# A change to a kernel

A Trainium2 kernel in raw Bass. Each change is traced through the code before it is run; then its result is given, and at the end why.

## The inputs

From the reference program:

~~~python
kernel_name = 'mk_gnn_ffn_d1_gnn_r16_8f972c'
~~~

The reference program's inputs, by name, type and shape:

~~~text
x: float32 [1250, 256]
src: int32 [40000]
dst: int32 [40000]
L0_gnn_W_l: float32 [256, 256]
L0_gnn_W_r: float32 [256, 256]
L0_gnn_att: float32 [4, 64]
L0_gnn_bias: float32 [256]
L0_gnn_gamma: float32 [256]
L0_gnn_beta: float32 [256]
L0_ffn_Wr: float32 [256, 64]
L0_ffn_br: float32 [64]
L0_ffn_W1: float32 [64, 256, 512]
L0_ffn_b1: float32 [64, 512]
L0_ffn_W2: float32 [64, 512, 256]
L0_ffn_b2: float32 [64, 256]
~~~

## The kernel

This version passes the check below. Parts that the changes do not touch are left out, as marked.

~~~python
from contextlib import ExitStack
import numpy as np
import concourse.bass as bass
from concourse import mybir
ALU = mybir.AluOpType
ACT = mybir.ActivationFunctionType
AX_X = mybir.AxisListType.X
F32 = mybir.dt.float32
BF16 = mybir.dt.bfloat16
I32 = mybir.dt.int32
P = 128
N, D = 1250, 256
# ... lines 13 to 15 left out
DX = HEADS * HX
NW = -(-N // P)
NREM = N - (NW - 1) * P
NPAD = NW * P
TILES = -(-E // P)
U = 3
B = 27
NI = -(-(TILES + NW - 1) // B) * B
NB, GPB = NI // B, B // U
BJ = B + 1
RB = HEADS * BJ
CH = 3
# ... lines 28 to 37 left out
MG, TS, LS = 6, 8, 3
# ... lines 39 to 42 left out
NE, HID, TOPK = 64, 512, 2
KC, HC = D // P, HID // P
CAP = 96
RING = 16
RG, GS, AHEAD = 26, 8, 3
# ... lines 48 to 50 left out
CG = 3
CHUNKS, RC = STEPS // CG, 2
assert STEPS % CG == 0 and RG - LAG <= GS and LAG >= 2 * GPB + LEAD
# ... lines 54 to 59 stand in the diff
    def __call__(self, ins):
        ins.then_inc(self.sem, 1)
        self.n += 1
        return self.n
    def then(self, ins):
        self(ins)
        self.eng.wait_ge(self.sem, self.n)
def col(ap, *sizes):
    shape = list(ap.shape)
    for s in sizes:
        ap = ap.unsqueeze(len(shape))
        shape.append(s)
    return ap.broadcast_to(shape)
def load_weights(eng, W1, W2, w1, w2, w_in, q, e):
    eng.dma_start(w1[q][:, :, :], W1[bass.ds(e, 1), :, :].rearrange("e (p c) n -> (e p) c n", c=KC)).then_inc(w_in[q], 16)
# ... lines 75 to 81 stand in the diff
                  .broadcast_to([P, n * P])).then_inc(rel_in[c % RC], 16)
def gather_group(nc, G, xl_tab, srcI, gathered, g):
    for u in range(U):
        nc.gpsimd.indirect_dma_start(out=G[:, g % RG, u * DX:(u + 1) * DX], out_offset=None, in_=xl_tab,
                                     in_offset=bass.IndirectOffsetOnAxis(ap=srcI[:, g * U + u:g * U + u + 1], axis=0)
# ... lines 87 to 90 left out
def gnn_moe(nc, x, src, dst, Wl, Wr, att, bias, gamma, beta, Rw, Rb, W1, b1, W2, b2, out):
    with ExitStack() as ctx:
        def sb(name, shape, dt=F32):
            return ctx.enter_context(nc.sbuf_tensor(name, shape, dt))
        def dram(name, shape, dt=F32):
            return nc.dram_tensor(name, shape, dt, kind="Internal").ap()
        def sem(name):
            return ctx.enter_context(nc.semaphore(name))
        srcp = dram("srcp", [ROWS, P], I32)
        dstp = dram("dstp", [ROWS, P], I32)
        xl_tab = dram("xl_tab", [NPAD, DX])
        rel_d = dram("rel_d", [NI, P], BF16)
# ... lines 103 to 110 stand in the diff
        xs = sb("xs", [P, NW, D])
# ... lines 112 to 118 stand in the diff
            def gsb(name, shape, dt=F32):
                return graph.enter_context(nc.sbuf_tensor(name, shape, dt))
            wrow = gsb("wrow", [1, STEPS + LAG, WPAD], I32)
            wblk = gsb("wblk", [1, -(-NB // 4) * 4], I32)
            xr3 = gsb("xr3", [P, NW * 3 * DX], BF16)
            attb = gsb("attb", [P, DX])
            identb = gsb("identb", [P, P], BF16)
# ... lines 126 to 132 stand in the diff
            M = gsb("M", [P, RM, U * P])
            msg = gsb("msg", [P, RA, U * D])
            marks = G[0:1, RG - MG:RG, :].rearrange("o g f -> o (g f)")
            edges = msg[0:CI, :, :].rearrange("p r f -> p (r f)")
            valid, gd, cut = (edges[:, k * CH * P:(k + 1) * CH * P].rearrange("p (c e) -> p c e", c=CH) for k in range(3))
            ends_out = sem("ends_out")
            node_phase(nc, locals())
            agg = sums.enter_context(nc.psum_tensor("agg", [P, NW * D], F32))
            graph_phase(nc, locals())
# ... lines 142 to 158 stand in the diff
         "x src dst Wl Wr att bias gamma beta srcp dstp xl_tab rel_d ends_d ident identb prow iota32 "
         "xs xn xr3 attb bg srcI wrow wblk G M gathered relb rel_in valid gd ends_out zslot zset").split())
    with ExitStack() as ctx:
        def sb(name, shape, dt=F32):
            return ctx.enter_context(nc.sbuf_tensor(name, shape, dt))
        def sem(name):
            return ctx.enter_context(nc.semaphore(name))
        spare = G[:, AHEAD:RG - MG, :].rearrange("p g f -> p (g f)")
        held = M[:, :, :].rearrange("p r f -> p (r f)")
        used = {}
        def inside(of, rows, *sizes):
            first, n = used.get(of, 0), int(np.prod(sizes))
# ... lines 171 to 177 left out
        before = inside("G", P, CH, NI)
# ... lines 179 to 189 left out
        pcol_i = sb("pcol_i", [P, CH], I32)
# ... lines 191 to 195 left out
        mv = sb("mv", [P, NW, 2])
        std = sb("std", [P, NW])
        rstd = sb("rstd", [P, NW])
# ... lines 199 to 202 left out
        psT = ctx.enter_context(nc.psum_tensor("psT", [P, 2, 512], F32))
        psX = ctx.enter_context(nc.psum_tensor("psX", [P, 2, 2, 512], F32))
# ... lines 205 to 207 left out
        x_in, w_in, c_in, pad_set, src_tab, dst_tab, last_in, src_in, dst_in, xl_out = map(sem, (
            "x_in", "w_in", "c_in", "pad_set", "src_tab", "dst_tab", "last_in", "src_in", "dst_in", "xl_out"))
# ... lines 210 to 217 left out
        block = ctx.enter_context(nc.Block())
# ... lines 219 to 223 left out
        def _(sp):
            sp.dma_start(xs[:, 0:NW - 1, :], x[0:(NW - 1) * P, :].rearrange("(w p) f -> p w f", p=P)).then_inc(x_in, 16)
            sp.wait_ge(zeroed, 1)
            sp.dma_start(xs[0:NREM, NW - 1, :], x[(NW - 1) * P:N, :]).then_inc(x_in, 16)
            for j, W in enumerate((Wl, Wr)):
                for c in range(KC):
                    sp.dma_start(by_head(Wlr[:, c, j, :])[:, :, 0:HD],
                                 W[c * P:(c + 1) * P, :].rearrange("p (h d) -> p h d", d=HD)).then_inc(w_in, 16)
            table = xl_tab.rearrange("(w p) f -> p w f", p=P)
            for i in range(NW // 2):
                sp.wait_ge(xlr_sb, i + 1)
                sp.dma_start(table[:, 2 * i:2 * i + 2, :], xlr[:, 2 * i:2 * i + 2, 0, :]).then_inc(xl_out, 16)
            sp.wait_ge(rel16_set, 1)
            sp.dma_start(rel_d.rearrange("(c k) e -> k c e", c=CH), rel16[:, :, :]).then_inc(rel_out, 16)
            sp.wait_ge(gd_set, 1)
            for k, e in enumerate((0, P - 1)):
                sp.dma_start(ends_d[k, k:k + NI].rearrange("(c p) -> p c", c=CH), gd[:, :, e],
                             allow_slow_non_contiguous=True).then_inc(ends_out, 16)
            sp.wait_ge(rel_out, 16)
            for c in range(RC):
                load_rel(sp, rel_d, relb, rel_in, c)
        @block.scalar
        def _(act):
# ... lines 247 to 253 left out
            for c in range(CH):
                n = min(P, TILES - c * P)
                act.dma_start(lastd[0:n, c:c + 1], dstp[c * P:c * P + n, P - 1:P],
                              allow_slow_non_contiguous=True).then_inc(last_in, 16)
            act.wait_ge(zeroed, 3)
            act.dma_start(by_head(attb[:, :])[:, :, 0:HD], att.unsqueeze(0).broadcast_to([P, HEADS, HD])).then_inc(c_in, 16)
            for i, a in enumerate((bias, gamma, beta)):
                act.dma_start(bg[:, i, :], a.unsqueeze(0).broadcast_to([P, D])).then_inc(c_in, 16)
            act.wait_ge(var_set, 1)
            nc.scalar.activation(std[:, :], rstd[:, :], ACT.Sqrt).then_inc(rooted, 1)
            for i in range(NW // 2):
                act.wait_ge(xT_ps, i + 1)
                nc.scalar.copy(xnT[:, :, 2 * i * P:(2 * i + 2) * P].rearrange("p c (w q) -> p w c q", q=P),
                               psT[:, i % 2, :].rearrange("p (w c q) -> p w c q", w=2, c=KC)).then_inc(xT_sb, 1)
            for j in range(2):
                for i in range(NW // 2):
                    n = j * (NW // 2) + i
                    act.wait_ge(proj, n + 1)
                    nc.scalar.copy(xlr[:, 2 * i:2 * i + 2, j, :], psX[:, n % 2, :, 0:DX]).then_inc(xlr_sb, 1)
# ... lines 273 to 277 left out
        def _(g):
            nc.gpsimd.memset(pad[:, 0, :], NPAD - 1).then_inc(pad_set, 1)
            nc.gpsimd.memset(pad[:, 1, :], 0).then_inc(pad_set, 1)
            nc.gpsimd.iota(iotai[:, :], pattern=[[1, NI]], base=0, channel_multiplier=0).then_inc(iotas, 1)
            nc.gpsimd.iota(kcol_i[:, :], pattern=[[CI, CH]], base=0, channel_multiplier=1).then_inc(iotas, 1)
            nc.gpsimd.iota(pcol_i[:, :], pattern=[[P, CH]], base=0, channel_multiplier=1).then_inc(iotas, 1)
            nc.gpsimd.memset(ident[:, :], 0.0).then_inc(consts, 1)
# ... lines 285 to 291 stand in the diff
                for c in range(CH):
                    nc.gpsimd.indirect_dma_start(out=to[:, c, :], out_offset=None, in_=tab,
                                                 in_offset=bass.IndirectOffsetOnAxis(ap=tcol_i[:, c:c + 1], axis=0)
                                                 ).then_inc(done, 16)
            g.wait_ge(srcI_set, 1)
            g.wait_ge(xl_out, 16 * (NW // 2))
            for r in range(AHEAD):
                gather_group(nc, G, xl_tab, srcI, gathered, r)
        @block.tensor
        def _(pe):
# ... lines 302 to 341 left out
        def _(dve):
            c = Chain(dve, dv)
            nc.vector.memset(xs[:, NW - 1, :], 0.0).then_inc(zeroed, 1)
            nc.vector.memset(lastd[:, :], 1 << 20).then_inc(zeroed, 1)
            c(nc.vector.memset(ones[:, :], 1.0))
            nc.vector.memset(by_head(attb[:, :])[:, :, HD:HX], 1.0).then_inc(zeroed, 1)
            dve.wait_ge(iotas, 3)
# ... lines 349 to 355 stand in the diff
            dve.wait_ge(consts, 2)
            c(nc.vector.tensor_copy(identb[:, :], ident[:, :]))
# ... lines 358 to 365 left out
            dve.sem_inc(before_set, 1)
            dve.wait_ge(x_in, 32)
# ... lines 368 to 373 left out
            nc.vector.tensor_scalar(rstd[:, :], mv[:, :, 1], LN_EPS, None, ALU.add).then_inc(var_set, 1)
            dve.wait_ge(c_in, 64)
            dve.wait_ge(w_in, 64)
# ... lines 377 to 420 left out
            for i in range(NW // 2):
# ... lines 422 to 424 left out
                c.then(V.tensor_tensor(rem[:, 2 * i:2 * i + 2, :], xr, part[0], ALU.subtract))
                c.then(V.tensor_copy(part[1], rem[:, 2 * i:2 * i + 2, :]))
                c(V.tensor_tensor(part[2], rem[:, 2 * i:2 * i + 2, :], part[1], ALU.subtract))
# ... lines 428 to 436 stand in the diff
        def sem(name):
            return ctx.enter_context(nc.semaphore(name))
        MT = [sb(f"MT{r}", [P, U * P], BF16) for r in range(RT)]
        L = [sb(f"L{r}", [P, U * DX]) for r in range(RL)]
        S = sb("S", [P, 2, HEADS, BJ])
# ... lines 442 to 444 left out
        X = sb("X", [RB, P])
# ... lines 446 to 460 left out
        one = sb("one", [RB, P])
        psE = ctx.enter_context(nc.psum_tensor("psE", [P, 2, 512], F32))
# ... lines 463 to 476 left out
        block = ctx.enter_context(nc.Block())
# ... lines 478 to 492 left out
        def _(sp):
# ... lines 494 to 496 left out
            sp.wait_ge(ends_out, 32)
            sp.wait_ge(marked, 2)
            for k in range(2):
                sp.dma_start(marks[:, k * (NI + 2):k * (NI + 2) + NI], ends_d[k:k + 1, k:k + NI]).then_inc(ends_in, 16)
# ... lines 501 to 505 left out
            sp.dma_start(tab_d[:, 0:1, :].rearrange("b o m -> o b m"), lead[:, :].unsqueeze(1).broadcast_to([1, NB, TAB])).then_inc(tab_out, 16)
            next_rel(3)
            sp.wait_ge(rows_set, 4)
            sp.dma_start(thr_d.unsqueeze(0), thr4).then_inc(marks_out, 16)
            sp.wait_ge(tab_out, 16 * (NB + 1))
            def mark(at, first, row):
                to = tab_d[:, first:first + row.shape[-1], at:at + 1].rearrange("b j o -> o b j")
                sp.dma_start(to, row, allow_slow_non_contiguous=True).then_inc(marks_out, 16)
            for first, last, before, after in ((T_PEN, T_PEN + P, linkpen[:, 0, :], linkpen[:, 1, :]), (T_GO, T_GO + P, link[:, 0:NI], linkb)):
                mark(first, 1, by_block(before))
                mark(last, 1, by_block(after))
                mark(last, 0, by_block(before)[:, :, 0:1])
            next_rel(4)
# ... lines 519 to 525 stand in the diff
                    next_rel(c)
# ... lines 527 to 537 stand in the diff
            sp.wait_ge(zout, 16 * n)
        @block.gpsimd
        def _(g):
            for s in range(AHEAD, STEPS):
                if GS <= s < RG:
                    g.wait_ge(consumed, s - GS + 1)
                if s == RG - MG:
                    g.wait_ge(marks_out, 16 * 7)
                if s >= RG:
                    g.wait_ge(freed, s - RG + 2)
                gather_group(nc, G, xl_tab, srcI, gathered, s)
            nc.gpsimd.tensor_tensor(xs[:, :, :], xs[:, :, :], bg[:, 2, :].unsqueeze(1).broadcast_to([P, NW, D]), ALU.add
                                    ).then_inc(folded, 1)
            nc.gpsimd.tensor_scalar(xn[:, :, :], xn[:, :, :], -1.0, None, ALU.add).then_inc(folded, 1)
            g.wait_ge(folded, 2)
        @block.tensor
        def _(pe):
            windows = [[pe.alloc_register(f"window{k}_{u}") for u in range(WPAD)] for k in range(2)]
            def expand(s, u, w):
# ... lines 557 to 562 left out
                turned = nc.tensor.matmul(psE[:, e, DX:DX + P], mt, identb[:, :], start=True, stop=True)
# ... lines 564 to 683 left out
        def _(dve):
# ... lines 685 to 831 left out
            for s in range(STEPS + LAG):
# ... lines 833 to 857 left out
                    rescale((s - LAG) // GPB)
                if 1 <= s <= STEPS:
# ... lines 860 to 867 stand in the diff
    MORE = -(-N // CAP) - 1
    PARTS = ((0, 0, 2), (0, 2, 5), (0, 5, B1W), (1, B1W, NW))
    with ExitStack() as ctx:
        def sb(name, shape, dt=F32):
            return ctx.enter_context(nc.sbuf_tensor(name, shape, dt))
        def sem(name):
# ... lines 874 to 880 stand in the diff
        vare = sb("vare", [P, 2, NW])
        std = sb("std2", [P, 2, NW])
        rstd = sb("rstd2", [P, 2, NW])
        Rws = sb("Rws", [P, KC, NE])
# ... lines 885 to 888 left out
        topf = sb("topf", [P, TOPK, NW])
        pick = sb("pick", [P, TOPK, NW, NE])
        both = sb("both", [P, NW, NE], BF16)
        ones = sb("onesb", [P, P], BF16)
# ... lines 893 to 898 stand in the diff
        fulls = sb("fulls", [P, MORE])
        over = sb("over", [P, NE, MORE])
# ... lines 901 to 908 left out
        psT = ctx.enter_context(nc.psum_tensor("psTr", [P, 2, 512], F32))
        psK = agg[:, 0:1024].rearrange("p (j n) -> p j n", j=2)
        psL = agg[:, 1024:2048].rearrange("p (j n) -> p j n", j=2)
        psO = agg[:, 2048:2048 + P]
# ... lines 913 to 917 left out
        hT_ps, hT_sb = sem("hT_ps"), sem("hT_sb")
        lg_ps, picked, ranked, shifted, expd, slots, moved, ov_set, ov_ps = map(
            sem, ("lg_ps", "picked", "ranked", "shifted_r", "expd_r", "slots", "moved", "ov_set", "ov_ps"))
        block = ctx.enter_context(nc.Block())
        @block.sync
        def _(sp):
            sp.dma_start(Rws[:, :, :], Rw.rearrange("(c p) n -> p c n", p=P)).then_inc(rw_in, 16)
            sp.dma_start(Rbb[:, :], Rb.unsqueeze(0).broadcast_to([P, NE])).then_inc(rw_in, 16)
            sp.dma_start(b1T[:, :, :], b1.rearrange("e (p m) -> p e m", m=HC)).then_inc(rw_in, 16)
            for q in range(RING):
                load_weights(sp, W1, W2, w1, w2, w_in, q, q)
            sp.wait_ge(rw_in, 48)
        @block.scalar
        def _(act):
            for i in range(NW // 2):
                act.wait_ge(z_set, i + 1)
                nc.scalar.activation(rz[:, 2 * i:2 * i + 2, :], z[:, 2 * i:2 * i + 2, :], ACT.Relu).then_inc(relu_set, 1)
                nc.scalar.activation(ez[:, 2 * i:2 * i + 2, :], z[:, 2 * i:2 * i + 2, :], ACT.Exp).then_inc(expz, 1)
            n = 0
            for r in range(2):
                for ws in GROUPS:
                    lo, hi = ws[0], ws[-1] + 1
                    n += 1
                    act.wait_ge(vard, n)
                    nc.scalar.activation(std[:, r, lo:hi], vare[:, r, lo:hi], ACT.Sqrt).then_inc(rooted, 1)
            for w in range(NW):
                act.wait_ge(hT_ps, w + 1)
                nc.scalar.copy(hT[:, w, :], psT[:, w % 2, 0:KC * P]).then_inc(hT_sb, 1)
            act.wait_ge(shifted, 1)
            nc.scalar.activation(gates[:, :, 1], diff[:, :], ACT.Exp).then_inc(expd, 1)
        @block.gpsimd
        def _(g):
            G = nc.gpsimd
            c = Chain(g, consts)
            c(G.memset(nil[:, :], 0.0))
            c.then(G.memset(ones[:, :], 1.0))
            c(G.affine_select(out=tri[:, :], in_=ones[:, :], compare_op=ALU.is_gt, fill=0.0, base=0,
                              pattern=[[1, P]], channel_multiplier=-1))
            for i in range(NW // 2):
                two = slice(2 * i, 2 * i + 2)
                g.wait_ge(relu_set, i + 1)
                G.tensor_tensor(rz[:, two, :], rz[:, two, :], xn[:, two, :], ALU.add).then_inc(lifted, 1)
            for w in range(NW):
                for j, (bank, lo, hi) in enumerate(PARTS):
                    if w == lo:
                        g.wait_ge(slots, j + 1)
                n = P if w < NW - 1 else NREM
                for k in range(TOPK):
                    G.indirect_dma_start(out=xs_d, out_offset=bass.IndirectOffsetOnAxis(ap=slot[0:n, k, w:w + 1], axis=0),
                                         in_=h_in[0:n, w, :], in_offset=None).then_inc(moved, 16)
            g.wait_ge(moved, 16 * TOPK * NW)
# ... lines 969 to 1002 left out
        def _(dve):
# ... lines 1004 to 1029 left out
            for j, ws in enumerate(GROUPS):
# ... lines 1031 to 1037 left out
                                             op0=ALU.mult, op1=ALU.add))
                dve.wait_ge(dv, c.n)
                variances(1, xs, ws)
# ... lines 1041 to 1050 stand in the diff
                lo, hi, n = ws[0], ws[-1] + 1, len(ws)
                dve.wait_ge(lg_ps, j + 1)
                c.then(V.tensor_tensor(lg[:, lo:hi, :], psL[:, j, 0:n * NE].rearrange("p (w e) -> p w e", e=NE),
                                       Rbb[:, :].unsqueeze(1).broadcast_to([P, n, NE]), ALU.add))
                for w in ws:
                    c(V.max(top[:, w, :], lg[:, w, :]))
                for w in ws:
                    dve.wait_ge(dv, c.n - n + 1)
# ... lines 1059 to 1064 stand in the diff
                dve.wait_ge(dv, c.n)
                last = V.tensor_tensor(both[:, lo:hi, :], pick[:, 0, lo:hi, :], pick[:, 1, lo:hi, :], ALU.add)
                if hi == NW:
# ... lines 1068 to 1070 left out
            V.tensor_tensor(diff[:, :], top[:, :, 1], top[:, :, 0], ALU.subtract).then_inc(shifted, 1)
# ... lines 1072 to 1084 left out
            for bank, lo, hi in PARTS:
                n, at = hi - lo, (lo - bank * B1W) * NE
# ... lines 1087 to 1099 left out
                V.tensor_copy(slot[:, :, lo:hi], slotf[:, :, lo:hi]).then_inc(slots, 1)
            c(V.tensor_copy(nov[:, :], upto[0:1, NE:NE + 1]))
            c.then(V.tensor_scalar(past[:, :], upto[:, 1:NE + 1], prow[:, 0:1], None, ALU.is_le))
# ... lines 1103 to 1123 stand in the diff
        psY = ctx.enter_context(nc.psum_tensor("psY", [P, 2, 512], F32))
        x_in = [sem(f"xe_in{r}") for r in range(XR)]
        y_out = [sem(f"y_out{r}") for r in range(YR)]
        biased = sem("biased")
        turned = sem("turned_e")
        xT_set = sem("xT_set")
        hid_ps = sem("hid_ps")
        hraw_set = sem("hraw_set")
        hT_ps = sem("hT_ps_e")
# ... lines 1133 to 1138 stand in the diff
            sp.dma_start(X[r][:, :], xs_d[bass.ds(e * CAP, CAP), :]).then_inc(x_in[r], 16)
        LASTG = NE // RING - 1
        @block.sync
        def _(sp):
# ... lines 1143 to 1164 stand in the diff
                    step(i, r, RING)
            for r in range(RING):
                step(LASTG, r, RING - 1 - r)
        @block.tensor
        def _(pe):
            pe.sem_inc(y_ps, RING)
            pe.sem_inc(hT_ps, 2)
            def turn(grp, r):
                e, b = grp * RING + r, r % 2
                x = r % XR
# ... lines 1175 to 1181 stand in the diff
                r, grp = r % RING, grp + r // RING
                pe.wait_ge(w_in[r], grp * 32 + 32)
                pe.wait_ge(xT_set, e + 3)
                pe.wait_ge(hraw_set, e + 1)
# ... lines 1186 to 1188 left out
                last.then_inc(hid_ps, 1)
            def hturn(grp, r):
                e, b = grp * RING + r, r % 2
                pe.wait_ge(hraw_set, e + 3)
                pe.wait_ge(hid_set, e + 1)
                for m in range(HC):
                    last = nc.tensor.transpose(psT[:, b, m * CAP:(m + 1) * CAP], hraw[:, b, m::HC], ident[0:CAP, 0:CAP])
                last.then_inc(hT_ps, 1)
            def second(grp, r):
                e, b = grp * RING + r, r % 2
                pe.wait_ge(hid_set, e + 3)
                pe.wait_ge(y_set, e + 1)
# ... lines 1201 to 1203 left out
                last.then_inc(y_ps, 1)
            def step(grp, r, left):
                if left >= 2:
                    first(grp, r + 2)
                if left >= 1:
                    hturn(grp, r + 1)
                if left >= 3:
                    turn(grp, r + 3)
                second(grp, r)
            turn(0, 0)
            turn(0, 1)
            first(0, 0)
            turn(0, 2)
# ... lines 1217 to 1222 stand in the diff
            dve.sem_inc(y_set, 2)
            def hidden(grp, r):
                e, b = grp * RING + r, r % 2
                dve.wait_ge(hT_ps, e + 3)
                dve.wait_ge(y_ps, e + RING - 1)
                nc.vector.tensor_tensor(hid[:, b, :].rearrange("p (m t) -> p m t", m=HC),
                                        psT[:, b, 0:HC * CAP].rearrange("p (m t) -> p m t", m=HC),
                                        b1T[:, bass.ds(e, 1), :].rearrange("p e m -> p (e m)").unsqueeze(2).broadcast_to([P, HC, CAP]),
                                        ALU.add).then_inc(biased, 1)
                dve.wait_ge(biased, e + 1)
                nc.vector.tensor_scalar(hid[:, b, :], hid[:, b, :], 0.0, None, ALU.max).then_inc(hid_set, 1)
            def step(grp, r, left):
# ... lines 1235 to 1248 stand in the diff
            act.sem_inc(hraw_set, 2)
            def copy_x(grp, r):
                e, b = grp * RING + r, r % 2
                act.wait_ge(turned, e + 1)
                nc.scalar.copy(xT[:, b, :], psX[:, b, 0:KC * CAP]).then_inc(xT_set, 1)
            def copy_h(grp, r):
                e, b = grp * RING + r, r % 2
                act.wait_ge(hid_ps, e + 1)
                act.wait_ge(hT_ps, e + 1)
                nc.scalar.copy(hraw[:, b, :], psH[0:CAP, b, :]).then_inc(hraw_set, 1)
            def step(grp, r, left):
                e = grp * RING + r
                if left >= 2:
                    copy_h(grp, r + 2)
                if left >= 3:
                    act.wait_ge(hid_ps, e + 2)
                    copy_x(grp, r + 3)
            copy_x(0, 0)
            copy_x(0, 1)
            copy_h(0, 0)
# ... lines 1269 to 1379 stand in the diff
    import concourse.bacc as bacc
    from concourse.bass_utils import run_bass_kernel_spmd
# ... lines 1382 to 1391 left out
~~~

## The check

Each version is built for the chip and then run in the instruction-level simulator with its race detector on. The run must end, and the outputs must be finite and agree with the reference within bounds. A version can fail by a data race, a semaphore race, a deadlock, NaN or inf, wrong values, a read of memory that it has not written, or a refusal by the build. The simulator fills memory that was never written with NaN and refuses most reads of bytes that still belong to an earlier tile.

## Change 1, to the kernel above

~~~diff
--- before.py
+++ after.py
@@ -54,6 +54,7 @@
 XR, YR = RING // 2, RING // 4
 OVB = (N * TOPK) // CAP
 SLOTS = (NE + OVB) * CAP
+XW = D + 2
 class Chain:
     def __init__(self, eng, sem):
         self.eng, self.sem, self.n = eng, sem, 0
@@ -75,7 +76,7 @@
     eng.dma_start(w2[q][:, :, :], W2[bass.ds(e, 1), :, :].rearrange("e (p m) n -> (e p) m n", m=HC)).then_inc(w_in[q], 16)
 def clear(eng, of, zslot, zout, lo, n):
     eng.dma_start(of.rearrange("(b s) f -> s b f", s=CAP)[:, bass.ds(lo, n), :],
-                  zslot[:, :].unsqueeze(1).broadcast_to([CAP, n, D])).then_inc(zout, 16)
+                  zslot[:, :].unsqueeze(1).broadcast_to([CAP, n, XW])).then_inc(zout, 16)
 def load_rel(eng, rel_d, relb, rel_in, c):
     n = CG * U
     eng.dma_start(relb[:, c % RC, :], rel_d[c * n:(c + 1) * n, :].rearrange("(o u) e -> o (u e)", o=1)
@@ -103,8 +104,8 @@
         tab_d = dram("tab_d", [NB, BJ, TAB])
         ends_d = dram("ends_d", [2, NI + 1])
         thr_d = dram("thr_d", [NB, 4, BJ])
-        xs_d = dram("xs_d", [SLOTS, D])
-        ys_d = dram("ys_d", [SLOTS, D])
+        xs_d = dram("xs_d", [SLOTS, XW])
+        yk_d = dram("yk_d", [N * TOPK + CAP, D])
         ident = sb("ident", [P, P])
         prow = sb("prow", [P, 1])
         iota32 = sb("iota32", [P, P])
@@ -112,7 +113,6 @@
         xn = sb("xn", [P, NW, D])
         bg = sb("bg", [P, 3, D])
         w_in = [sem(f"w_in{q}") for q in range(RING)]
-        fetched = [sem(f"fetched{w}") for w in range(NW // 2)]
         w1, w2 = [], []
         sums = ctx.enter_context(ExitStack())
         with ExitStack() as graph:
@@ -126,7 +126,7 @@
             srcI = gsb("srcI", [P, NI], I32)
             G = gsb("G", [P, RG, U * DX])
             gathered = [sem(f"gathered{r}") for r in range(GS)]
-            zslot = gsb("zslot", [CAP, D])
+            zslot = gsb("zslot", [CAP, XW])
             zset, zout = sem("zslot_set"), sem("zslot_out")
             relb = gsb("relb", [P, RC, CG * U * P], BF16)
             rel_in = [sem(f"rel_in{c}") for c in range(RC)]
@@ -142,17 +142,16 @@
         for q in range(RING):
             w1.append(ctx.enter_context(nc.sbuf_tensor(f"w1_{q}", [P, KC, HID], F32)))
             w2.append(ctx.enter_context(nc.sbuf_tensor(f"w2_{q}", [P, HC, D], F32)))
-        h_in = sb("h_in", [P, NW, D])
+        h_in = sb("h_in", [P, NW, XW])
         gates = sb("gates", [P, NW, TOPK])
         slot = sb("slot", [P, TOPK, NW], I32)
         nov = sb("nov", [1, 1], I32)
         ovx = sb("ovx", [1, OVB], I32)
+        ovf = sb("ovf", [1, OVB])
         b1T = sb("b1T", [P, NE, HC])
         route_phase(nc, locals())
         sums.close()
         expert_phase(nc, locals())
-        overflow_phase(nc, locals())
-        combine_phase(nc, locals())
 def node_phase(nc, v):
     (x, src, dst, Wl, Wr, att, bias, gamma, beta, srcp, dstp, xl_tab, rel_d, ends_d, ident, identb, prow, iota32,
      xs, xn, xr3, attb, bg, srcI, wrow, wblk, G, M, gathered, relb, rel_in, valid, gd, ends_out, zslot, zset) = (v[k] for k in (
@@ -285,7 +284,8 @@
             g.wait_ge(consts, 1)
             nc.gpsimd.affine_select(out=ident[:, :], in_=ident[:, :], compare_op=ALU.not_equal, fill=1.0, base=0,
                                     pattern=[[-1, P]], channel_multiplier=1).then_inc(consts, 1)
-            nc.gpsimd.memset(zslot[:, :], 0.0).then_inc(zset, 1)
+            nc.gpsimd.memset(zslot[:, 0:D], 0.0).then_inc(zset, 1)
+            nc.gpsimd.memset(zslot[:, D:D + 1], -1.0).then_inc(zset, 1)
             g.wait_ge(t_set, 1)
             for to, tab, filled, done in ((srcT, srcp, src_tab, src_in), (dstT, dstp, dst_tab, dst_in)):
                 g.wait_ge(filled, 32)
@@ -349,7 +349,8 @@
             c(nc.vector.tensor_copy(iotak[:, :], iotai[:, :]))
             c(nc.vector.tensor_copy(kcol[:, :], kcol_i[:, :]))
             c(nc.vector.tensor_copy(pcol[:, :], pcol_i[:, :]))
-            c(nc.vector.tensor_copy(prow[:, :], pcol_i[:, 0:1]))
+            c.then(nc.vector.tensor_copy(prow[:, :], pcol_i[:, 0:1]))
+            nc.vector.tensor_scalar(zslot[:, D + 1:XW], prow[0:CAP, :], float(N * TOPK), None, ALU.add).then_inc(zset, 1)
             c(nc.vector.tensor_copy(iota32[:, :], iotai[:, 0:P]))
             c(nc.vector.memset(wrow[:, :, :], 0))
             c(nc.vector.memset(wblk[:, :], 0))
@@ -428,9 +429,9 @@
             dve.wait_ge(dv, c.n)
 def graph_phase(nc, v):
     (xl_tab, rel_d, tab_d, ends_d, thr_d, ident, identb, prow, bg, xs, xn, xr3, attb, srcI, wrow, wblk, G, M, msg, gathered, relb, rel_in,
-     marks, valid, gd, cut, ends_out, zslot, zset, zout, xs_d, ys_d, agg) = (v[k] for k in (
+     marks, valid, gd, cut, ends_out, zslot, zset, zout, xs_d, agg) = (v[k] for k in (
          "xl_tab rel_d tab_d ends_d thr_d ident identb prow bg xs xn xr3 attb srcI wrow wblk G M msg gathered relb rel_in "
-         "marks valid gd cut ends_out zslot zset zout xs_d ys_d agg").split())
+         "marks valid gd cut ends_out zslot zset zout xs_d agg").split())
     with ExitStack() as ctx:
         def sb(name, shape, dt=F32):
             return ctx.enter_context(nc.sbuf_tensor(name, shape, dt))
@@ -519,7 +520,7 @@
             sp.wait_ge(marks_out, 16 * 7)
             for b in range(2):
                 load_tabs(sp, b)
-            sp.wait_ge(zset, 1)
+            sp.wait_ge(zset, 3)
             n = 0
             for c in range(RC, CHUNKS):
                 if c > 4:
@@ -527,11 +528,9 @@
                 if c % (GPB // CG) == 2:
                     p = c // (GPB // CG)
                     b = p - 2
-                    for of, lo, m in ((xs_d, 0, NE + OVB), (ys_d, NE, OVB)):
-                        first, last = lo + p * m // NB, lo + (p + 1) * m // NB
-                        if last > first:
-                            clear(sp, of, zslot, zout, first, last - first)
-                            n += 1
+                    first, last = p * (NE + OVB) // NB, (p + 1) * (NE + OVB) // NB
+                    clear(sp, xs_d, zslot, zout, first, last - first)
+                    n += 1
                     if b >= 0:
                         sp.wait_ge(alpha, b + 1)
                         load_tabs(sp, b + 2)
@@ -860,8 +859,8 @@
                     score(s - 1)
             dve.wait_ge(agged, STEPS)
 def route_phase(nc, v):
-    (ident, prow, iota32, Rw, Rb, b1, xs_d, h_in, gates, slot, nov, ovx, b1T) = (v[k] for k in (
-        "ident prow iota32 Rw Rb b1 xs_d h_in gates slot nov ovx b1T").split())
+    (ident, prow, iota32, Rw, Rb, b1, xs_d, h_in, gates, slot, nov, ovx, ovf, b1T) = (v[k] for k in (
+        "ident prow iota32 Rw Rb b1 xs_d h_in gates slot nov ovx ovf b1T").split())
     (bg, xs, xn, agg, W1, W2, w1, w2, w_in) = (v[k] for k in "bg xs xn agg W1 W2 w1 w2 w_in".split())
     GROUPS = (range(0, 6), range(6, NW))
     B1W = 512 // NE
@@ -874,7 +873,7 @@
             return ctx.enter_context(nc.semaphore(name))
         z = sb("z", [P, NW, D])
         ez = sb("ez", [P, NW, D])
-        rz = h_in
+        rz = h_in[:, :, 0:D]
         hT = ez
         stats = sb("stats2", [P, 2, NW, 6])
         mv = sb("mv2", [P, 2, NW, 2])
@@ -893,6 +892,7 @@
         tri = sb("tri", [P, P], BF16)
         nil = sb("nil", [P, 512], BF16)
         live = sb("live", [P, 1])
+        prow2 = sb("prow2", [P, 1])
         cnt = sb("cnt", [P, NE])
         more = sb("more", [P, NE])
         zrow = sb("zrow", [P, NE])
@@ -1041,10 +1041,12 @@
             for j, ws in enumerate(GROUPS):
                 inverse_roots(1, ws, j + 3)
                 for w in ws:
-                    V.tensor_scalar(h_in[:, w, :], xs[:, w, :], mv[:, 1, w, 0:1], rstd[:, 1, w:w + 1], ALU.subtract, ALU.mult
+                    V.tensor_scalar(h_in[:, w, 0:D], xs[:, w, :], mv[:, 1, w, 0:1], rstd[:, 1, w:w + 1], ALU.subtract, ALU.mult
                                     ).then_inc(normed, 1)
             c(V.memset(zrow[:, :], 0.0))
             c(V.memset(upto[:, 0:1], 0.0))
+            c.then(V.tensor_scalar(prow2[:, :], prow[:, :], float(TOPK), 1.0, ALU.mult, ALU.add))
+            c(V.tensor_scalar(h_in[:, :, D + 1], iota32[:, 0:NW], float(TOPK * P), prow2[:, 0:1], ALU.mult, ALU.add))
             c(V.tensor_scalar(fulls[:, :], iota32[:, 1:MORE + 1], float(CAP), None, ALU.mult))
             c.then(V.tensor_scalar(live[:, :], prow[:, :], float(NREM), None, ALU.is_lt))
             for j, ws in enumerate(GROUPS):
@@ -1059,6 +1061,7 @@
                     c(V.max_index(topi[:, w, :], top[:, w, :], lg[:, w, :]))
                 dve.wait_ge(dv, c.n)
                 c.then(V.tensor_copy(topf[:, :, lo:hi], topi[:, lo:hi, 0:TOPK].rearrange("p w k -> p k w")))
+                c(V.tensor_copy(h_in[:, lo:hi, D], topf[:, 0, lo:hi]))
                 for k in range(TOPK):
                     c(V.tensor_tensor(pick[:, k, lo:hi, :], iota32[:, 0:NE].unsqueeze(1).broadcast_to([P, n, NE]),
                                       topf[:, k, lo:hi].unsqueeze(2).broadcast_to([P, n, NE]), ALU.is_equal))
@@ -1103,21 +1106,27 @@
             V.tensor_reduce(ovc[:, :], past[:, :], AX_X, ALU.add).then_inc(ov_set, 1)
             dve.wait_ge(ov_ps, 1)
             c(V.tensor_scalar(ovx[:, :], psO[0:1, 0:OVB], float(NE - 1), None, ALU.min))
+            c(V.tensor_scalar(ovf[:, :], psO[0:1, 0:OVB], float(NE - 1), None, ALU.min))
             dve.wait_ge(dv, c.n)
 def expert_phase(nc, v):
-    (ident, W1, W2, b2, xs_d, ys_d, b1T) = (v[k] for k in "ident W1 W2 b2 xs_d ys_d b1T".split())
-    w1, w2, w_in = (v[k] for k in "w1 w2 w_in".split())
+    (ident, iota32, W1, W2, b2, xs_d, yk_d, b1T, nov, ovx, ovf) = (v[k] for k in "ident iota32 W1 W2 b2 xs_d yk_d b1T nov ovx ovf".split())
+    (out, xs, gates, w1, w2, w_in) = (v[k] for k in "out xs gates w1 w2 w_in".split())
     with ExitStack() as ctx:
         def sb(name, shape, dt=F32):
             return ctx.enter_context(nc.sbuf_tensor(name, shape, dt))
         def sem(name):
             return ctx.enter_context(nc.semaphore(name))
         b2e = [sb(f"b2e_{r}", [CAP, D]) for r in range(XR)]
-        X = [sb(f"X{r}", [CAP, D]) for r in range(XR)]
+        X = [sb(f"X{r}", [CAP, XW]) for r in range(XR)]
         xT = sb("xT", [P, 2, KC * CAP])
         hraw = sb("hraw", [CAP, 2, HID])
         hid = sb("hid", [P, 2, HC * CAP])
         Y = [sb(f"Y{r}", [CAP, D]) for r in range(YR)]
+        top0 = sb("top0", [CAP, YR])
+        row = sb("row", [CAP, YR], I32)
+        orow = sb("orow", [1, CAP, XW - D])
+        orow_i = sb("orow_i", [1, CAP], I32)
+        yg = [w1[w][:, :, :].rearrange("p c n -> p (c n)")[:, 0:TOPK * D].rearrange("p (k f) -> p k f", k=TOPK) for w in range(NW)]
         psX = ctx.enter_context(nc.psum_tensor("psXe", [P, 2, 512], F32))
         psH = ctx.enter_context(nc.psum_tensor("psH", [P, 2, 512], F32))
         psT = ctx.enter_context(nc.psum_tensor("psHT", [P, 2, 512], F32))
@@ -1133,6 +1142,11 @@
         hid_set = sem("hid_set")
         y_ps = sem("y_ps")
         y_set = sem("y_set")
+        y_free = sem("y_free")
+        is_top, row_set = sem("is_top"), sem("row_set")
+        came, went, seen, orow_set = sem("came"), sem("went"), sem("seen"), sem("orow_set")
+        fetched = [sem(f"fetched{w}") for w in range(NW)]
+        half, full, outs = sem("half"), sem("full"), sem("outs")
         block = ctx.enter_context(nc.Block())
         def load_tokens(sp, r, e):
             sp.dma_start(b2e[r][:, :], b2[bass.ds(e, 1), :].broadcast_to([CAP, D])).then_inc(x_in[r], 16)
@@ -1143,22 +1157,64 @@
             for r in range(XR):
                 load_tokens(sp, r, r)
             def step(grp, r, tokens, weights):
-                e, q = grp * RING + r, r % YR
+                e = grp * RING + r
                 sp.wait_ge(y_set, e + 3)
-                sp.dma_start(ys_d[bass.ds(e * CAP, CAP), :], Y[q][:, :]).then_inc(y_out[q], 16)
                 if tokens:
+                    sp.wait_ge(row_set, e + 1)
                     load_tokens(sp, r % XR, grp * RING + (r + XR))
                 if weights:
                     load_weights(sp, W1, W2, w1, w2, w_in, r, grp * RING + (r + RING))
             with sp.Fori(0, LASTG) as i:
                 for r in range(RING):
                     step(i, r, True, True)
-            for r in range(RING):
-                step(LASTG, r, r < RING - XR, False)
+            for r in range(RING - XR):
+                step(LASTG, r, True, False)
+            n = sp.value_load(nov[0:1, 0:1], min_val=0, max_val=OVB)
+            for r in range(YR):
+                sp.wait_ge(y_out[r], 16 * (NE // YR))
+            with sp.If(n > 0):
+                reg = sp.alloc_register("at")
+                sp.sem_inc(went, 16 * CAP)
+                with sp.Fori(0, OVB) as k:
+                    sp.wait_ge(went, k * (16 * CAP) + 16 * CAP)
+                    sp.sem_inc(seen, 1)
+                    e = sp.value_load(ovx[0:1, bass.ds(k, 1)], min_val=0, max_val=NE - 1)
+                    sp.dma_start(w1[0][:, :, :], W1[bass.ds(e, 1), :, :].rearrange("e (p c) n -> (e p) c n", c=KC)).then_inc(came, 16)
+                    sp.dma_start(w2[0][:, :, :], W2[bass.ds(e, 1), :, :].rearrange("e (p m) n -> (e p) m n", m=HC)).then_inc(came, 16)
+                    sp.dma_start(b2e[0][:, :], b2[bass.ds(e, 1), :].broadcast_to([CAP, D])).then_inc(came, 16)
+                    sp.dma_start(X[0][:, :], xs_d[bass.ds((k + NE) * CAP, CAP), :]).then_inc(came, 16)
+                    sp.dma_start(orow[:, :, :], xs_d[bass.ds((k + NE) * CAP, CAP), D:XW].unsqueeze(0), allow_slow_non_contiguous=True
+                                 ).then_inc(came, 16)
+                    sp.wait_ge(orow_set, k + 1)
+                    sp.wait_ge(y_set, k + NE + 3)
+                    sp.sem_inc(seen, 1)
+                    for p in range(CAP):
+                        sp.load(reg, orow_i[0:1, p:p + 1])
+                        at = sp.snap(reg, min_val=0, max_val=N * TOPK + CAP - 1)
+                        sp.dma_start(yk_d[bass.ds(at, 1), :], Y[0][p:p + 1, :]).then_inc(went, 16)
+                sp.wait_ge(went, OVB * (16 * CAP) + 16 * CAP)
+            for w in range(NW):
+                n = P if w < NW - 1 else NREM
+                sp.dma_start(yg[w][0:n, :, :], yk_d[TOPK * w * P:TOPK * (w * P + n), :].rearrange("(p k) f -> p k f", k=TOPK)
+                             ).then_inc(fetched[w], 16)
+            for w in range(NW):
+                n = P if w < NW - 1 else NREM
+                sp.wait_ge(full, w + 1)
+                sp.dma_start(out[w * P:w * P + n, :], xs[0:n, w, :]).then_inc(outs, 16)
+            sp.wait_ge(outs, 16 * NW)
         @block.gpsimd
         def _(g):
+            for e in range(NE):
+                q = e % YR
+                g.wait_ge(y_set, e + 3)
+                g.wait_ge(row_set, e + 1)
+                nc.gpsimd.indirect_dma_start(out=yk_d, out_offset=bass.IndirectOffsetOnAxis(ap=row[:, q:q + 1], axis=0),
+                                             in_=Y[q][:, :], in_offset=None).then_inc(y_out[q], 16)
+                if e >= 2:
+                    g.wait_ge(y_out[(e - 2) % YR], 16 * ((e - 2) // YR + 1))
+                    g.sem_inc(y_free, 1)
             for r in range(YR):
-                g.wait_ge(y_out[r], 16 * (NE // YR) + 16)
+                g.wait_ge(y_out[r], 16 * (NE // YR))
         def groups(eng, step):
             with eng.Fori(0, LASTG) as i:
                 for r in range(RING):
@@ -1175,7 +1231,7 @@
                 pe.wait_ge(x_in[x], grp * (32 * (RING // XR)) + 32 * (r // XR + 1))
                 pe.wait_ge(xT_set, e + 1)
                 for c in range(KC):
-                    last = nc.tensor.transpose(psX[:, b, c * CAP:(c + 1) * CAP], X[x][:, c::KC], ident[0:CAP, 0:CAP])
+                    last = nc.tensor.transpose(psX[:, b, c * CAP:(c + 1) * CAP], X[x][:, c:D:KC], ident[0:CAP, 0:CAP])
                 last.then_inc(turned, 1)
             def first(grp, r):
                 e, b = grp * RING + r, r % 2
@@ -1217,6 +1273,27 @@
             first(0, 1)
             hturn(0, 0)
             groups(pe, step)
+            n = pe.value_load(nov[0:1, 0:1], min_val=0, max_val=OVB)
+            with pe.If(n > 0):
+                with pe.Fori(0, OVB) as k:
+                    pe.wait_ge(came, k * 80 + 80)
+                    for c in range(KC):
+                        last = nc.tensor.transpose(psX[:, 0, c * CAP:(c + 1) * CAP], X[0][:, c:D:KC], ident[0:CAP, 0:CAP])
+                    last.then_inc(turned, 1)
+                    pe.wait_ge(xT_set, k + NE + 3)
+                    for c in range(KC):
+                        last = nc.tensor.matmul(psH[0:CAP, 0, :], xT[:, 0, c * CAP:(c + 1) * CAP], w1[0][:, c, :],
+                                                start=(c == 0), stop=(c == KC - 1))
+                    last.then_inc(hid_ps, 1)
+                    pe.wait_ge(hraw_set, k + NE + 3)
+                    for m in range(HC):
+                        last = nc.tensor.transpose(psT[:, 0, m * CAP:(m + 1) * CAP], hraw[:, 0, m::HC], ident[0:CAP, 0:CAP])
+                    last.then_inc(hT_ps, 1)
+                    pe.wait_ge(hid_set, k + NE + 3)
+                    for m in range(HC):
+                        last = nc.tensor.matmul(psY[0:CAP, 0, 0:D], hid[:, 0, m * CAP:(m + 1) * CAP], w2[0][:, m, :],
+                                                start=(m == 0), stop=(m == HC - 1))
+                    last.then_inc(y_ps, 1)
         @block.vector
         def _(dve):
             dve.sem_inc(hid_set, 2)
@@ -1235,14 +1312,47 @@
                 e, b = grp * RING + r, r % 2
                 if left >= 1:
                     hidden(grp, r + 1)
+                q, x = r % YR, r % XR
+                dve.wait_ge(y_free, e + 1)
+                dve.wait_ge(x_in[x], grp * (32 * (RING // XR)) + 32 * (r // XR + 1))
+                nc.vector.tensor_tensor(top0[:, q:q + 1], X[x][:, D:D + 1], iota32[0:CAP, bass.ds(e, 1)], ALU.is_equal).then_inc(is_top, 1)
+                dve.wait_ge(is_top, e + 1)
+                nc.vector.tensor_tensor(row[:, q:q + 1], X[x][:, D + 1:XW], top0[:, q:q + 1], ALU.subtract).then_inc(row_set, 1)
                 dve.wait_ge(y_ps, e + RING + 1)
-                q = r % YR
-                dve.wait_ge(y_out[q], grp * (16 * (RING // YR)) + 16 * (r // YR + 1))
                 nc.vector.tensor_tensor(Y[q][:, :], psY[0:CAP, b, 0:D], b2e[r % XR][:, :], ALU.add).then_inc(y_set, 1)
-            for q in range(YR):
-                dve.sem_inc(y_out[q], 16)
+            dve.sem_inc(y_free, YR)
             hidden(0, 0)
             groups(dve, step)
+            n = dve.value_load(nov[0:1, 0:1], min_val=0, max_val=OVB)
+            with dve.If(n > 0):
+                with dve.Fori(0, OVB) as k:
+                    e = dve.value_load(ovx[0:1, bass.ds(k, 1)], min_val=0, max_val=NE - 1)
+                    dve.wait_ge(came, k * 80 + 80)
+                    nc.vector.tensor_tensor(orow[:, :, 0], orow[:, :, 0], ovf[0:1, bass.ds(k, 1)].broadcast_to([1, CAP]), ALU.is_equal
+                                            ).then_inc(is_top, 1)
+                    dve.wait_ge(is_top, k + NE + 1)
+                    nc.vector.tensor_tensor(orow_i[:, :], orow[:, :, 1], orow[:, :, 0], ALU.subtract).then_inc(orow_set, 1)
+                    dve.wait_ge(turned, k + NE + 1)
+                    nc.vector.tensor_copy(xT[:, 0, :], psX[:, 0, 0:KC * CAP]).then_inc(xT_set, 1)
+                    dve.wait_ge(hid_ps, k + NE + 1)
+                    nc.vector.tensor_copy(hraw[:, 0, :], psH[0:CAP, 0, :]).then_inc(hraw_set, 1)
+                    dve.wait_ge(hT_ps, k + NE + 3)
+                    nc.vector.tensor_tensor(hid[:, 0, :].rearrange("p (m t) -> p m t", m=HC),
+                                            psT[:, 0, 0:HC * CAP].rearrange("p (m t) -> p m t", m=HC),
+                                            b1T[:, bass.ds(e, 1), :].rearrange("p e m -> p (e m)").unsqueeze(2).broadcast_to([P, HC, CAP]),
+                                            ALU.add).then_inc(biased, 1)
+                    dve.wait_ge(biased, k + NE + 1)
+                    nc.vector.tensor_scalar(hid[:, 0, :], hid[:, 0, :], 0.0, None, ALU.max).then_inc(hid_set, 1)
+                    dve.wait_ge(y_ps, k + NE + RING + 1)
+                    nc.vector.tensor_tensor(Y[0][:, :], psY[0:CAP, 0, 0:D], b2e[0][:, :], ALU.add).then_inc(y_set, 1)
+            for w in range(NW):
+                n = P if w < NW - 1 else NREM
+                dve.wait_ge(fetched[w], 16)
+                nc.vector.scalar_tensor_tensor(out=xs[0:n, w, :], in0=yg[w][0:n, 0, :], scalar=gates[0:n, w, 0:1],
+                                               in1=xs[0:n, w, :], op0=ALU.mult, op1=ALU.add).then_inc(half, 1)
+                dve.wait_ge(half, w + 1)
+                nc.vector.scalar_tensor_tensor(out=xs[0:n, w, :], in0=yg[w][0:n, 1, :], scalar=gates[0:n, w, 1:2],
+                                               in1=xs[0:n, w, :], op0=ALU.mult, op1=ALU.add).then_inc(full, 1)
         @block.scalar
         def _(act):
             act.sem_inc(xT_set, 2)
@@ -1269,111 +1379,6 @@
             copy_x(0, 2)
             copy_h(0, 1)
             groups(act, step)
-def overflow_phase(nc, v):
-    (ident, W1, W2, b2, xs_d, ys_d, b1T, nov, ovx) = (v[k] for k in "ident W1 W2 b2 xs_d ys_d b1T nov ovx".split())
-    with ExitStack() as ctx:
-        def sb(name, shape, dt=F32):
-            return ctx.enter_context(nc.sbuf_tensor(name, shape, dt))
-        def sem(name):
-            return ctx.enter_context(nc.semaphore(name))
-        w1 = sb("ow1", [P, KC, HID])
-        w2 = sb("ow2", [P, HC, D])
-        b2e = sb("ob2e", [CAP, D])
-        X = sb("oX", [CAP, D])
-        xT = sb("oxT", [P, KC * CAP])
-        hid = sb("ohid", [P, HC * CAP])
-        Y = sb("oY", [CAP, D])
-        psX = ctx.enter_context(nc.psum_tensor("opsX", [P, 512], F32))
-        psH = ctx.enter_context(nc.psum_tensor("opsH", [P, 512], F32))
-        psY = ctx.enter_context(nc.psum_tensor("opsY", [P, 512], F32))
-        came, went, turned, xT_set, hid_ps, biased, hid_set, y_ps, y_set = map(sem, (
-            "came", "went", "oturned", "oxT_set", "ohid_ps", "obiased", "ohid_set", "oy_ps", "oy_set"))
-        block = ctx.enter_context(nc.Block())
-        @block.sync
-        def _(sp):
-            n = sp.value_load(nov[0:1, 0:1], min_val=0, max_val=OVB)
-            with sp.If(n > 0):
-                sp.sem_inc(went, 16)
-                with sp.Fori(0, OVB) as k:
-                    sp.wait_ge(went, k * 16 + 16)
-                    e = sp.value_load(ovx[0:1, bass.ds(k, 1)], min_val=0, max_val=NE - 1)
-                    sp.dma_start(w1[:, :, :], W1[bass.ds(e, 1), :, :].rearrange("e (p c) n -> (e p) c n", c=KC)).then_inc(came, 16)
-                    sp.dma_start(w2[:, :, :], W2[bass.ds(e, 1), :, :].rearrange("e (p m) n -> (e p) m n", m=HC)).then_inc(came, 16)
-                    sp.dma_start(b2e[:, :], b2[bass.ds(e, 1), :].broadcast_to([CAP, D])).then_inc(came, 16)
-                    sp.dma_start(X[:, :], xs_d[bass.ds((k + NE) * CAP, CAP), :]).then_inc(came, 16)
-                    sp.wait_ge(y_set, k + 1)
-                    sp.dma_start(ys_d[bass.ds((k + NE) * CAP, CAP), :], Y[:, :]).then_inc(went, 16)
-                sp.wait_ge(went, OVB * 16 + 16)
-        @block.tensor
-        def _(pe):
-            n = pe.value_load(nov[0:1, 0:1], min_val=0, max_val=OVB)
-            with pe.If(n > 0):
-                with pe.Fori(0, OVB) as k:
-                    pe.wait_ge(came, k * 64 + 64)
-                    for c in range(KC):
-                        last = nc.tensor.transpose(psX[:, c * CAP:(c + 1) * CAP], X[:, c::KC], ident[0:CAP, 0:CAP])
-                    last.then_inc(turned, 1)
-                    pe.wait_ge(xT_set, k + 1)
-                    for m in range(HC):
-                        for c in range(KC):
-                            last = nc.tensor.matmul(psH[:, m * CAP:(m + 1) * CAP], w1[:, c, m::HC],
-                                                    xT[:, c * CAP:(c + 1) * CAP], start=(c == 0), stop=(c == KC - 1))
-                    last.then_inc(hid_ps, 1)
-                    pe.wait_ge(hid_set, k + 1)
-                    for m in range(HC):
-                        last = nc.tensor.matmul(psY[0:CAP, 0:D], hid[:, m * CAP:(m + 1) * CAP], w2[:, m, :],
-                                                start=(m == 0), stop=(m == HC - 1))
-                    last.then_inc(y_ps, 1)
-        @block.vector
-        def _(dve):
-            n = dve.value_load(nov[0:1, 0:1], min_val=0, max_val=OVB)
-            with dve.If(n > 0):
-                with dve.Fori(0, OVB) as k:
-                    e = dve.value_load(ovx[0:1, bass.ds(k, 1)], min_val=0, max_val=NE - 1)
-                    dve.wait_ge(turned, k + 1)
-                    nc.vector.tensor_copy(xT[:, :], psX[:, 0:KC * CAP]).then_inc(xT_set, 1)
-                    dve.wait_ge(hid_ps, k + 1)
-                    nc.vector.tensor_tensor(hid[:, :].rearrange("p (m t) -> p m t", m=HC),
-                                            psH[:, 0:HC * CAP].rearrange("p (m t) -> p m t", m=HC),
-                                            b1T[:, bass.ds(e, 1), :].rearrange("p e m -> p (e m)").unsqueeze(2).broadcast_to([P, HC, CAP]),
-                                            ALU.add).then_inc(biased, 1)
-                    dve.wait_ge(biased, k + 1)
-                    nc.vector.tensor_scalar(hid[:, :], hid[:, :], 0.0, None, ALU.max).then_inc(hid_set, 1)
-                    dve.wait_ge(y_ps, k + 1)
-                    nc.vector.tensor_tensor(Y[:, :], psY[0:CAP, 0:D], b2e[:, :], ALU.add).then_inc(y_set, 1)
-def combine_phase(nc, v):
-    out, xs, ys_d, slot, gates, fetched = (v[k] for k in "out xs ys_d slot gates fetched".split())
-    with ExitStack() as ctx:
-        def sem(name):
-            return ctx.enter_context(nc.semaphore(name))
-        yg = ctx.enter_context(nc.sbuf_tensor("yg", [P, NW, TOPK, D], F32))
-        half, full, outs = sem("half"), sem("full"), sem("outs")
-        block = ctx.enter_context(nc.Block())
-        @block.gpsimd
-        def _(g):
-            for w in range(NW):
-                n = P if w < NW - 1 else NREM
-                for k in range(TOPK):
-                    nc.gpsimd.indirect_dma_start(out=yg[0:n, w, k, :], out_offset=None, in_=ys_d,
-                                                 in_offset=bass.IndirectOffsetOnAxis(ap=slot[0:n, k, w:w + 1], axis=0)
-                                                 ).then_inc(fetched[w // 2], 16)
-        @block.vector
-        def _(dve):
-            for w in range(NW):
-                n = P if w < NW - 1 else NREM
-                dve.wait_ge(fetched[w // 2], 64)
-                nc.vector.scalar_tensor_tensor(out=xs[0:n, w, :], in0=yg[0:n, w, 0, :], scalar=gates[0:n, w, 0:1],
-                                               in1=xs[0:n, w, :], op0=ALU.mult, op1=ALU.add).then_inc(half, 1)
-                dve.wait_ge(half, w + 1)
-                nc.vector.scalar_tensor_tensor(out=xs[0:n, w, :], in0=yg[0:n, w, 1, :], scalar=gates[0:n, w, 1:2],
-                                               in1=xs[0:n, w, :], op0=ALU.mult, op1=ALU.add).then_inc(full, 1)
-        @block.sync
-        def _(sp):
-            for w in range(NW):
-                n = P if w < NW - 1 else NREM
-                sp.wait_ge(full, w + 1)
-                sp.dma_start(out[w * P:w * P + n, :], xs[0:n, w, :]).then_inc(outs, 16)
-            sp.wait_ge(outs, 16 * NW)
 _INS = ["x", "src", "dst", "L0_gnn_W_l", "L0_gnn_W_r", "L0_gnn_att", "L0_gnn_bias", "L0_gnn_gamma", "L0_gnn_beta",
         "L0_ffn_Wr", "L0_ffn_br", "L0_ffn_W1", "L0_ffn_b1", "L0_ffn_W2", "L0_ffn_b2"]
 def kernel(**inputs):
~~~

### Trace

1. Hunks in order.
- `XW = D + 2` = 258. `xs_d`, `zslot`, `h_in` and `X[r]` widen to 258. `ys_d` becomes `yk_d` with 2500 + 96 = 2596 rows.
- `zslot` gets -1 in column 256 and 2500 + s in column 257. `zset` is now awaited at 3.
- The clearing loop handles `xs_d` only.
- Route phase: `rz` is a slice of `h_in`; `prow2` and `ovf` are new; `h_in` columns 256 and 257 are filled.
- Expert phase: `top0`, `row`, an indirect scatter by gpsimd, `y_free`, the overflow loop merged in, and the combine merged in with `yg` inside `w1`.
- `overflow_phase` and `combine_phase` are removed.

2. Clearing. `zslot[:, 0:D]` and `zslot[:, D:D + 1]` come from gpsimd and `zslot[:, D + 1:XW]` from DVE, on disjoint bytes, each with `.then_inc(zset, 1)`. `sp.wait_ge(zset, 3)` needs all three. `prow` is now written through `c.then`, so the same-engine read of it waits. Every column has a writer. GPB/CG = 3, so p takes every value 0..NB-1 and the ranges cover 90 blocks. The removed guard `last > first` only matters if NB exceeds 90. NI must fit CH*P = 384 (`ends_d[...]` is viewed with c=CH over P-sized tiles at most), so NB is at most 14. The DMA shapes are [96, n, 258] on both sides.

3. Route columns. `prow2` = 2p + 1 ends with `c.then`. Column 257 = 256w + 2p + 1 = 2*token + 1, and the later `c.then` on `live` waits for its completion. Column 256 copies `topf[:, 0, lo:hi]`; the `dve.wait_ge(dv, c.n)` after the picks covers it. The scatter waits on `slots`, which DVE raises later, so both columns are in place when gpsimd reads `h_in[0:n, w, :]`. Relative waits such as `c.n - n + 1` shift with the chain count. The `h_in` readers on the tensor engine are left out; `Rws` is laid out `(c p)`, and nothing printed decides how they slice.

4. Space. Route grows by about 80 + 4 + 104 bytes; expert by 64 + 16 + 16 + 768 + 384 bytes. Expert total is roughly 157 KiB of persistent tensors (128 KiB weights, xs, xn, h_in and small ones) plus 30 KiB, well below 208 KiB. PSUM: four tensors of two banks, 8 banks after `sums.close()`.

5. Row arithmetic. For token t held by its top expert, `top0` = 1 and row = 2t + 1 - 1 = 2t; for its second, 2t + 1. Unfilled slot s has column 256 = -1, so row = 2500 + s, at most 2595. All integers are exact in fp32. `iota32[0:CAP, bass.ds(e, 1)]` reaches column 63 of 128. Inputs start at partition 0 in SBUF, and `row` is I32 written from an fp32 result: legal.

6. Does `y_free` protect Y, row and top0? DVE adds 4 first. At step e it waits `y_free` >= e + 1. Steps 0..3 pass on the initial 4. At e = 4 one increment is needed: gpsimd at its e = 2 issues scatter 2, then waits `y_out[0]` >= 16 (scatter 0 landed) and increments. At e = 63, 60 increments are needed, the last after scatter 59 landed. gpsimd at e' = 61 needs `y_set` 64, which DVE step 61 gives. No cycle, and slot 63 % 4 = 3 was last used by scatter 59.

7. `y_out[q]`: waiting for scatter e-2 occurs before scatter e+2 is issued on that semaphore, so each threshold has one possible meeting set. The final 16*16 = 256 is the full total. The old seed `dve.sem_inc(y_out[q], 16)` is gone together with the old +16.

8. X reuse. sp waits `y_set` e+3, then `row_set` e+1, before refilling X[r % 8] and b2e. The DVE reads of columns 256 and 257 are thereby finished, and PE's transpose is finished through `y_set`. DVE waits `x_in` 32, 64, ... exactly as PE does.

9. Do unfilled slots collide? Scatters e, e-1 and e-2 may be in flight together, since gpsimd before scatter e has confirmed only e-3. All write rows 2500 + s wherever slot s is padding, with different data. The Trainium skill says two DMAs through one engine are not write-ordered, so on the chip those bytes are undetermined. Rows 2500 and up are never read: the fetch ends at TOPK*(9*128 + 98) = 2500. Values are unharmed. Whether the detector resolves indirect destinations by row is not printed; the passing route phase already has 20 unwaited scatters into one `xs_d`, with distinct rows. This remains the main exposure.

10. Overflow thresholds, k = 0. `turned` 65, `hid_ps` 65, `biased` 65, `is_top` 65 follow 64 unseeded counts. `xT_set`, `hraw_set`, `hT_ps`, `hid_set` and `y_set` are seeded with 2, so NE + 3 = 67 is the first new one. `y_ps` 16 + 64 + 1 = 81. `came` is five DMAs, 80 per trip. `went` adds 96*16 = 1536 per trip; trip k waits (k+1)*1536 and the end waits 27*1536. The increments match through k = 25.

11. Overflow hazards. The loads into w1[0], X[0] and orow follow `went`, so every prior row store has landed; DVE and PE are gated by `came`. `sp.load(reg, orow_i...)` follows `orow_set`. ACT's earlier reads of psX and psH are behind `y_set`, `y_out`, then `came`. Banks pass from PE to DVE by semaphores. Padding rows differ within a trip.

12. Combine. `yg[w]` overlays `w1[w]`, 512 of 1024 floats. All y_out waits imply all `y_set`, hence PE finished reading weights; in overflow the last `went` does the same. Rows 0..2499 each have one writer, main or overflow, before the fetch. `fetched[w]` 16 gates DVE; `half` and `full` gate the second add and the store. The removed phases' barriers are replaced by these waits.

13. Weighing. All counts, shapes and buffer reuses close. The riskiest access is the scatter into `yk_d`: its real rows are distinct and `sp.wait_ge(y_out[r], 16 * (NE // YR))` orders them before the fetch. The overlapping padding rows could be reported as a data race, but do not affect the output. Forecast: a pass, with a data race as the alternative.

Verdict before the run: it passes the check (chance of passing: 66 in 100).

### Result

The version failed with a data race.

~~~text
RaceCondition: Single-core race (core 0)
WRITE(yk_d) without proper synchronization with prior op WRITE(yk_d) that updates y_out0 to 16, but this WRITE only waited on y_out0 >= 0. Both are SDMA packets (numbered per (queue, engine) ring, over the whole run, in the order their producers registered them): prior is packet #350 on SWDGE queue 0 (qPoolDynamic) engine 9; current is packet #351 on SWDGE queue 0 (qPoolDynamic) engine 9: same ring (engine 9), but no packet from #350 up to (not including) #351 carries DMB or WB, and a bit on the later packet itself orders nothing before it. Remedy: DMB or WB on the earlier packet (or one betwe [cut]
Prior Instruction I-20018 :  PL DMACopy out=[dt.float32@yk_d_set:[[256, 2596], [1, 256]]] in=[dt.float32@Y0_set:[[256, 96], [1, 256]], dt.int32@row_set:[[4, 96], [1, 1]], R[Pool_last_index_20016]] queue=qPoolDynamic mode=Copy oob_is_err=True cce_op=AluOpType.bypass single_packet=False ant_dge_precooked=False  update:S[y_out0]+=16
Current Instruction I-20023 :  PL DMACopy out=[dt.float32@yk_d_set:[[256, 2596], [1, 256]]] in=[dt.float32@Y1_set:[[256, 96], [1, 256]], dt.int32@row_set+1:[[4, 96], [1, 1]], R[Pool_last_index_20021]] queue=qPoolDynamic mode=Copy oob_is_err=True cce_op=AluOpType.bypass single_packet=False ant_dge_precooked=False  update:S[y_out1]+=16
~~~

## Trying a fix

Step 9 found this. Packets #350 and #351 on engine 9 belong to scatters 0 (`y_out0`) and 1 (`y_out1`), likely hitting one padding row 2500 + s. The second waited only for `y_out0 >= 0`. Before scatter e, gpsimd must await scatter e - 1. The message's remedy is cut.

~~~diff
--- before.py
+++ after.py
@@ -1207,11 +1207,11 @@
             for e in range(NE):
                 q = e % YR
+                if e >= 1:
+                    g.wait_ge(y_out[(e - 1) % YR], 16 * ((e - 1) // YR + 1))
+                    g.sem_inc(y_free, 1)
                 g.wait_ge(y_set, e + 3)
                 g.wait_ge(row_set, e + 1)
                 nc.gpsimd.indirect_dma_start(out=yk_d, out_offset=bass.IndirectOffsetOnAxis(ap=row[:, q:q + 1], axis=0),
                                              in_=Y[q][:, :], in_offset=None).then_inc(y_out[q], 16)
-                if e >= 2:
-                    g.wait_ge(y_out[(e - 2) % YR], 16 * ((e - 2) // YR + 1))
-                    g.sem_inc(y_free, 1)
             for r in range(YR):
                 g.wait_ge(y_out[r], 16 * (NE // YR))
~~~

Each scatter now follows the full landing of its predecessor, so writes to a shared padding row are ordered. `y_free` gains 63 increments, of which DVE needs 60 beyond its initial 4; increment e - 3 needs only scatter e - 4, so no cycle forms. Space is unchanged. Overflow stores use distinct rows within a trip and `went` between trips. The main risk is a second fault in the merged overflow or combine code that the early stop hid. Chance of passing: 77 in 100.

The patched version passed the check.

The run confirms that no race is reported once each scatter awaits the one before; the patched version was not run on a chip. The patch cures the fault with more order than needed: writes to distinct real rows wait too, and the overlap of up to three scatters is given up. The try's "gpsimd must await scatter e - 1" is too strong, since distinct padding rows for scatters in flight together would also do.

## Why change 1 failed

The deciding rule, in the message and the Trainium skill alike: packets on one ring do not order their writes. Before the change, expert e stored to `ys_d[bass.ds(e * CAP, CAP), :]`, a block of its own with its padding inside, so stores in flight could not overlap. The shared padding rows took that away. The overlap leaves only padding bytes undetermined, and the fetch stops before row 2500, so the output should not change (not run on a chip).

The trace in hindsight. Step 9 reached the pair, called it the main exposure and left it unsettled: "Values are unharmed. Whether the detector resolves indirect destinations by row is not printed". It weighed output values, although the check fails any data race by itself. The open question did not matter either: a detector that resolves rows sees both scatters write 2500 + s wherever both leave slot s unfilled, and one that does not sees two whole-`yk_d` writes. The passing route phase, with 20 unwaited scatters to distinct rows of `xs_d`, spoke for the first case. Setting `zslot[:, D + 1:XW]`, which has no expert term, beside the late `g.wait_ge(y_out[(e - 2) % YR], ...)` would have shown an unordered overlap, very likely already at scatters 0 and 1: 2500 assignments over 64 experts average 39 of 96 slots.

Step 13 repeated the error with "All counts, shapes and buffer reuses close" and ranked the collision as an alternative. Step 9's count of three scatters in flight was right; the patched version brings it to one. Step 4's 157 KiB is low, without bearing on the fault: the weights, `xs`, `xn` and `h_in` alone take about 158 KiB per partition, and `bg`, `b1T`, `ident` and `iota32` bring it to about 163, still well below 208 with the other 30.

To carry over. When a change scatters several buffers by computed rows with more than one DMA in flight, check that the dump rows for padding are distinct among all of them, or that a wait orders the scatters that share them: under this check, overlapping unordered writes fail even if nobody reads the bytes.
